# A change to a kernel

A Trainium2 kernel in raw Bass. Each change is traced through the code before it is run; then its result is given, and at the end why.

## The inputs

From the reference program:

~~~python
kernel_name = 'mk_macaron_d1_jaxref_r8_a52be8'
_drawn_inputs = setup_inputs
def setup_inputs(seed: int=0):
    np.random.seed(seed)
    _w = jnp.asarray
    def _L0_attn_setup():
        import jax, jax.numpy as jnp
        import numpy as np
        E = 256
        H = 3
        key = jax.random.key(seed)
        ks = jax.random.split(key, 6)
        B, N = (4, 256)
        x = jax.random.normal(ks[0], (B, N, E), dtype=jnp.float32)
        Wq = jax.random.normal(ks[1], (H, E, E), dtype=jnp.float32) * 0.02
        Wk = jax.random.normal(ks[2], (H, E, E), dtype=jnp.float32) * 0.02
        Wv = jax.random.normal(ks[3], (H, E, E), dtype=jnp.float32) * 0.02
        fc_w = jax.random.normal(ks[4], (E, E), dtype=jnp.float32) * 0.02
        fc_b = jax.random.normal(ks[5], (E,), dtype=jnp.float32) * 0.02
        return {'x': x, 'Wq': Wq, 'Wk': Wk, 'Wv': Wv, 'fc_w': fc_w, 'fc_b': fc_b}
    _L0_attn_in = _L0_attn_setup()
    def _L0_ffn_setup():
        import jax, jax.numpy as jnp
        import numpy as np
        B, S, H = (1, 128, 256)
        F = 128
        E = 16
        K = 2
        NS = 1
        ROUTE_SCALE = 1.0
        key = jax.random.key(seed)
        ks = jax.random.split(key, 8)
        def w(k, shape, fan_in):
            return jax.random.normal(k, shape, jnp.float32) * fan_in ** (-0.5)
        return {'hidden_states': jax.random.normal(ks[0], (B, S, H), jnp.float32), 'gate_w': w(ks[1], (H, E), H), 'expert_bias': jnp.zeros((E,), jnp.float32), 'shared_gate_w': w(ks[2], (H, F * NS), H), 'shared_up_w': w(ks[3], (H, F * NS), H), 'shared_down_w': w(ks[4], (F * NS, H), F * NS), 'experts_gate_up': w(ks[5], (E, H, 2 * F), H), 'experts_down': w(ks[6], (E, F, H), F)}
    _L0_ffn_in = _L0_ffn_setup()
    _d = {'L0_attn_x': _L0_attn_in['x'], 'L0_attn_Wq': _L0_attn_in['Wq'], 'L0_attn_Wk': _L0_attn_in['Wk'], 'L0_attn_Wv': _L0_attn_in['Wv'], 'L0_attn_fc_w': _L0_attn_in['fc_w'], 'L0_attn_fc_b': _L0_attn_in['fc_b'], 'L0_ffn_gate_w': _L0_ffn_in['gate_w'], 'L0_ffn_expert_bias': _L0_ffn_in['expert_bias'], 'L0_ffn_shared_gate_w': _L0_ffn_in['shared_gate_w'], 'L0_ffn_shared_up_w': _L0_ffn_in['shared_up_w'], 'L0_ffn_shared_down_w': _L0_ffn_in['shared_down_w'], 'L0_ffn_experts_gate_up': _L0_ffn_in['experts_gate_up'], 'L0_ffn_experts_down': _L0_ffn_in['experts_down']}
    _x0 = _d['L0_attn_x']
    _d['L0_attn_x'] = jax.random.normal(jax.random.fold_in(jax.random.key(seed), 1), (4, 512, 256), dtype=_x0.dtype)
    del _x0
    return _d
def setup_inputs(seed=0):
    import zlib
    import numpy as np
    out = dict(_drawn_inputs(seed))
    spreads = {'L0_ffn_expert_bias': (0.0, 0.1)}
    factors = {'L0_attn_Wq': 8.0,
     'L0_attn_Wk': 8.0,
     'L0_attn_Wv': 6.719,
     'L0_attn_fc_w': 7.094,
     'L0_attn_fc_b': 4.942}
    for name, (base, spread) in spreads.items():
        noise = np.random.default_rng([zlib.crc32(name.encode()), seed]).standard_normal(out[name].shape)
        drawn = base * np.exp(spread * noise) if base else spread * noise
        out[name] = jnp.asarray(drawn.astype(out[name].dtype))
    for name, factor in factors.items():
        out[name] = (out[name] * factor).astype(out[name].dtype)
    return out
~~~

## The kernel

This version passes the check below. Parts that the changes do not touch are left out, as marked.

~~~python
from contextlib import ExitStack
import numpy as np
import concourse.bass as bass
from concourse import mybir
F32 = mybir.dt.float32
F32R = mybir.dt.float32r
F16 = mybir.dt.float16
I32 = mybir.dt.int32
U32 = mybir.dt.uint32
ALU = mybir.AluOpType
ACT = mybir.ActivationFunctionType
AX = mybir.AxisListType.X
P = 128
# ... lines 14 to 19 left out
def macaron(nc, x_in, w_pack, wq, wk, wv, fc_t, fc_b, gate, bias, pack, out):
    B, N, H = x_in.shape
    T = B * N
    NT = T // P
    TB = N // P
    KH = H // P
    NW = w_pack.shape[0]
    E = NW - 1
    F = P
    HEADS = wq.shape[0]
    TOPK = 2
# ... lines 31 to 40 left out
    ROUND = 1.5 * float(P << 23)
    SLOT_TILES = T * TOPK // P + E - 1
    EPS = 1e-5
    WCOLS = KH * 2 * F + H
# ... lines 45 to 48 left out
    BOUNDED = "tile_expert is a count of is_le over E ends, held at E - 1 by a min"
    Q_SCALE = 1.0 / float(np.sqrt(H))
    H_LAG, LAG = 3, 4
    STAGES = 6
    ROWS = 4
# ... lines 54 to 59 left out
    LATE_T = (B - 1) * TB
    FULL_TILES = (LATE_T * TOPK * P - E * (P - 1)) // P + 1
# ... lines 62 to 66 left out
    ROW = H + 16
    SLAB = T + P
# ... lines 69 to 88 left out
    def row_value(n):
        return 16 * (n // ROWS + 1)
# ... lines 91 to 106 left out
    slab_dram = nc.dram_tensor("slab_dram", (E * SLAB + P, ROW), F32, kind="Internal").ap()
# ... lines 108 to 111 left out
    with ExitStack() as ctx:
        def sbuf(name, shape, dt):
            return ctx.enter_context(nc.sbuf_tensor(name, shape, dt))
# ... lines 115 to 119 left out
        w_hi = sbuf("w_hi", [P, NW * WCOLS], F32R)
        w_lo = sbuf("w_lo", [P, NW * WCOLS], F32R)
# ... lines 122 to 138 left out
        stage = sbuf("stage", [P, 2 * WCOLS], F32)
        raw = sbuf("raw", [P, 2048], F32)
# ... lines 141 to 144 left out
        before = sbuf("before", [P, P], F16)
# ... lines 146 to 151 left out
        tile_at = sbuf("tile_at", [P, SLOT_TILES + 1], F32)
        token_no = sbuf("token_no", [P, NT], F32)
        gate_sp = sbuf("gate_sp", [P, 2, KH, E], F32R)
        shift = sbuf("shift", [P, NT], F32)
# ... lines 156 to 160 left out
        minus_half, tile_start, tile_expert = columns[:, 0:TB], columns[:, TB:TB + 1], columns[:, TB + 1:TB + 2]
        top8 = sbuf("top8", [P, NT, 8], F32)
        top8_at = sbuf("top8_at", [P, NT, 8], U32)
# ... lines 164 to 168 left out
        tile_sb = sbuf("tile_sb", [P, TOPK, NT], F32)
        rounded = sbuf("rounded", [P, E + 1], F32)
        unround = sbuf("unround", [P, E + 1], F32)
        ends = sbuf("ends", [P, E + 1], F32)
        tile_le = sbuf("tile_le", [P, E], F32)
        gather_at = sbuf("gather_at", [P, SLOT_TILES + 1], U32)
        reach = sbuf("reach", [P, TOPK, TB, E], F32)
        slab_at = sbuf("slab_at", [P, E], F32)
# ... lines 177 to 183 stand in the diff
        row_max, row_sum, row_inv = (softmax_row[:, i] for i in range(3))
        bank = [ctx.enter_context(nc.psum_tensor(f"bank{i}", [P, BANK], F32)) for i in range(8)]
        fcb_sb = route[:, 6, 0:H]
        stages = [buf[:, i * WCOLS:(i + 1) * WCOLS] for buf in (stage, raw, stage_more) for i in range(2)]
        fold_in = [route[:, 0:4, :].rearrange("p (m k) h -> p m k h", m=2),
                   stage_more[:, 0:1024].rearrange("p (m k h) -> p m k h", m=2, k=KH)]
        late_flat = xn_all[:].rearrange("p t h -> p (t h)")
        late_rows = late_flat[:, 0:TB * ROW].rearrange("p (t w) -> p t w", t=TB)
        xn_late = [raw[:, at:at + H] for at in (2 * WCOLS, 2 * WCOLS + H)]
        pair_buf = stage[:].rearrange("p (i h) -> p i h", i=PAIRS)
        xt32 = [route[:, 4 + i, :].rearrange("p (k n) -> p k n", k=KH) for i in range(2)]
        front_x = [[x_front[:], xT[:, 1], xT[:, 0], g_sp[:]], [xT[:, 0], x_front[:], g_sp[:], xT[:, 1]]]
        shared_h = [xn[:].rearrange("p i h -> p (i h)"), raw[:, 2 * WCOLS:2 * WCOLS + N]]
# ... lines 197 to 200 left out
        first_xn = raw[:, 0:TB * H].rearrange("p (t h) -> p t h", t=TB)
        row_buf = [raw[:, 0:1024].rearrange("p (i h) -> p i h", i=ROWS), stage[:, 0:ROWS * ROW].rearrange("p (i h) -> p i h", i=ROWS)]
        y_buf = [pair_buf, raw[:, 0:Y_BUFS * H].rearrange("p (i h) -> p i h", i=Y_BUFS)]
        zero_rows = stage[:, ROWS * ROW:ROWS * ROW + ROW]
        slab_src = stage[:, 0:TB * ROW].rearrange("p (i h) -> p i h", i=TB)
# ... lines 206 to 208 left out
        h_buf = raw[:, 1792:2048].rearrange("p (i f) -> p i f", i=2)
# ... lines 210 to 212 left out
        e32 = raw[:, 0:2 * N].rearrange("p (i n) -> p i n", i=2)
# ... lines 214 to 221 left out
        expert_at = top8_at[0:1].rearrange("p t k -> p (t k)").bitcast(I32)[:, 0:AT_LOADS * PER_LOAD]
# ... lines 223 to 225 left out
        score, biased, where = tiles_by_expert(0), tiles_by_expert(1), tiles_by_expert(6)
        work = tiles_by_expert(4, TOPK)
        consts = bank[3]
        picks = [bank[2][:].rearrange("p (k t e) -> p k t e", k=TOPK, t=NT), tiles_by_expert(2, TOPK)]
        expert_nos, lane_nos, unrounds = ([consts[:, 0:E], expert_no[:]], [consts[:, E:E + P], lane_no16[:]],
                                          [consts[:, E + P:2 * E + P + 1], unround[:]])
        tiles = [consts[:, 192:192 + TOPK * NT].rearrange("p (k t) -> p k t", k=TOPK)]
        tile_les = [consts[:, 256:256 + E], tile_le[:]]
# ... lines 234 to 250 stand in the diff
            return score_t[1 if r == 1 else b % 2]
        def rank_batch(b):
            return bank[SIDE_BANK if b < B - 1 else FRONT_BANK][:, 0:(TB + 1) * E].rearrange("p (t e) -> p t e", t=TB + 1)
        def o_tile(q):
            return bank[O_BANKS[q // 2]][:, (q % 2) * H:(q % 2 + 1) * H]
        def shared_banks(r, b):
            if r == 1:
                return ((7, 5), (1, 0), (3, 2), (0, 1))[b]
            if b >= EARLY_SHARED:
# ... lines 260 to 289 left out
        s_score, s_choice, s_route = sem("s_score"), sem("s_choice"), sem("s_route")
        s_rank, s_counted, s_packed = sem("s_rank"), sem("s_counted"), sem("s_packed")
# ... lines 292 to 295 left out
        s_row_late = sems("s_row_late", ROWS)
# ... lines 297 to 301 left out
        s_row = sems("s_row", ROWS)
# ... lines 303 to 326 left out
        def side_pieces(u, b, attn_side, ffn_side):
            if b + 1 < B:
                next(attn_side[b + 1], None)
            else:
                next(ffn_side[b], None)
        def side_pieces_late(u, b, ffn_side):
            if b > 0:
                next(ffn_side[b], None)
        def pe_program():
# ... lines 336 to 356 left out
            def prev_turn(t):
                nonlocal bank7_prev
# ... lines 359 to 369 left out
            def prev_front(b):
                nonlocal bank7_score
# ... lines 372 to 420 left out
            def shared_gu(r, b):
# ... lines 422 to 437 left out
                elif r == 1 and b == 1:
                    pe.wait_ge(s_xt_lo, BASE[1] + FULL_TILES)
                elif r == 1 and b == 2:
                    pe.wait_ge(s_act, BASE[1] + FULL_TILES)
# ... lines 442 to 494 left out
            def pack_experts(r):
                pe.wait_ge(s_counted, r + 1)
                pe.matmul(packed, tile_expert, ident[:, 0:AT_LOADS * PER_LOAD], start=True, stop=True,
                          skip_group_check=True).then_inc(s_packed, 1)
            def pack_table(late):
                pe.wait_ge(s_counted, 2 + late)
# ... lines 501 to 566 left out
            def ffn(r, between, lo=0, hi=NI):
# ... lines 568 to 583 left out
                for s in range(lo, hi + LAG):
# ... lines 585 to 596 left out
                    if s < hi:
                        pe.wait_ge((s_row_late if r == 1 else s_row)[s % ROWS], row_value(s))
# ... lines 599 to 605 left out
                        turn(bank[XT_BANKS[s % 2]], row_buf[r][:, s % ROWS, 0:H]).then_inc(s_xt, 1)
# ... lines 607 to 797 left out
        def act_program():
# ... lines 799 to 1080 left out
            ffn(1, late_front, 0, FULL_TILES, late_score_front)
            shared_hi(1, 1)
            shared_hi(1, 2)
            ffn(1, lambda s: None, FULL_TILES)
# ... lines 1085 to 1089 left out
        def dve_program():
            routed = 0
            def chained(instruction):
                nonlocal routed
                routed += 1
                instruction.then_inc(s_route, 1)
                dve.wait_ge(s_route, routed)
            def split_weight(n):
                cols = slice(order[n] * WCOLS, (order[n] + 1) * WCOLS)
                dve.wait_ge(s_whi, LOADED.index(n) + 1)
                dve.tensor_tensor(w_lo[:, cols], stages[PLACE[n]], w_hi[:, cols].bitcast(F32),
                                  ALU.subtract).then_inc(s_wlo_dve, 1)
# ... lines 1102 to 1117 left out
            def norm_rows(dst, t):
                return dve.tensor_scalar(dst, x_sb[:, t, :], moments[:, t, 0:1], rstd[:, t:t + 1], ALU.subtract,
                                         ALU.mult)
# ... lines 1121 to 1140 left out
            def front_lo(r, n):
# ... lines 1142 to 1144 left out
                dve.tensor_tensor(x[:, 1], bank[n % 2 if r == 0 else LATE_T_BANKS[half]][:].rearrange("p (k n) -> p k n", k=KH), x[:, 0].bitcast(F32),
                                  ALU.subtract).then_inc(s_pair_lo, 1)
            def shared_mul(r, b):
# ... lines 1148 to 1151 left out
                dve.tensor_tensor(up, up, shared_gated(r, b), ALU.mult).then_inc(s_smul, 1)
            def shared_lo(r, b):
                dve.wait_ge(s_shi, r * B + b + 1)
                dve.tensor_tensor(shared_turned(r, b)[:, 1], bank[shared_banks(r, b)[1]][:], shared_turned(r, b)[:, 0].bitcast(F32),
                                  ALU.subtract).then_inc(s_slo, 1)
            def shared_sink(r, b, halves=(0, 1)):
                c = r * B + b
                for half in halves:
# ... lines 1160 to 1166 left out
                    dve.scalar_tensor_tensor(out=rows, in0=bank[shared_y_banks(r, b)[half]][:].rearrange("p (i h) -> p i h", i=2), scalar=0.5,
                                             in1=rows, op0=ALU.mult, op1=ALU.add).then_inc(s_ssink, 1)
            def choose(r, t0, t1):
                n = t1 - t0
                nonlocal routed
# ... lines 1172 to 1186 left out
                dve.tensor_tensor(biased[:, t0:t1], scores, bias_sb[:].unsqueeze(1).to_broadcast([P, n, E]),
                                  ALU.add).then_inc(s_biased, 1)
                dve.wait_ge(s_biased, done)
                for t in range(t0, t1):
                    dve.max(top8[:, t, :], biased[:, t, :]).then_inc(s_route, 1)
                    routed += 1
                yield
                dve.wait_ge(s_route, routed)
                for t in range(t0, t1):
                    dve.max_index(top8_at[:, t, :], top8[:, t, :], biased[:, t, :]).then_inc(s_route, 1)
                    routed += 1
                if r == 1 and t1 == NT:
                    yield
                dve.wait_ge(s_route, routed)
                for k in range(TOPK):
# ... lines 1202 to 1204 left out
                    dve.tensor_tensor(dst, expert_nos[r].unsqueeze(1).to_broadcast([P, n, E]),
                                      top8_at[:, t0:t1, k:k + 1].to_broadcast([P, n, E]), ALU.is_equal).then_inc(
                                          s_route, 1)
                    routed += 1
                dve.wait_ge(s_route, routed)
                dve.tensor_tensor(choice[:, t0:t1], picks[r][:, 0, t0:t1],
                                  second[:, t0:t1] if r == 0 else picks[r][:, 1, t0:t1], ALU.add).then_inc(s_choice, 1)
                if r == 0:
                    dve.tensor_copy(picks[r][:, 1, t0:t1], second[:, t0:t1]).then_inc(s_route, 1)
                    routed += 1
                yield
            def slab_rows(b):
                nonlocal routed
                t0, t1 = b * TB, (b + 1) * TB
                ranks = rank_batch(b)
                dve.wait_ge(s_rank, 3 + b)
                dve.tensor_tensor(here, ranks[:, 0:TB, :], slab_to[:].unsqueeze(1).to_broadcast([P, TB, E]),
                                  ALU.add).then_inc(s_route, 1)
                routed += 1
                dve.wait_ge(s_route, routed)
                chained(dve.tensor_tensor(slab_to[:], slab_to[:], ranks[:, TB, :], ALU.add))
                if b == B - 1:
                    yield
                chained(dve.tensor_tensor(reach[:], picks[1][:, :, t0:t1], here.unsqueeze(1).to_broadcast([P, TOPK, TB, E]),
                                          ALU.mult))
                chained(dve.tensor_reduce(addr[:, :, t0:t1], reach[:], AX, ALU.add))
                dve.tensor_copy(addr_i[:, :, t0:t1], addr[:, :, t0:t1]).then_inc(s_addr, 1)
                yield
# ... lines 1233 to 1236 left out
                norm_rows(slab_src[:, t % TB, 0:H], t).then_inc(s_again, 1)
            def slab_side(u, b, late):
                t = SLAB_NORM.get((b, u % PER_BATCH * 2 + late))
                if t is not None:
                    row_again(t)
            def tile_table(late):
                if late:
                    dve.tensor_scalar(zero_at[:], slab_to[:], token_no[:, 0:1], None, ALU.add).then_inc(s_zero_at, 1)
# ... lines 1245 to 1304 stand in the diff
            def write_table(late):
                experts_at, rows_at, n = TABLE[late]
                src = bank[FRONT_BANK if late else SIDE_BANK][0:1, TABLE_AT:TABLE_AT + 2 * n]
                dve.wait_ge(s_packed, 2 + late)
                dve.tensor_scalar(table[0:1, experts_at:experts_at + n], src[:, 0:n], float(WCOLS), None, ALU.mult).then_inc(
                    s_route, 1)
                nonlocal routed
                routed += 1
                dve.wait_ge(s_route, routed)
                dve.tensor_scalar(table[0:1, rows_at:rows_at + n], src[:, n:2 * n], float(P),
                                  float(E * SLAB), ALU.mult, ALU.min).then_inc(s_experts, 1)
            def slots(r):
                nonlocal routed
                dve.wait_ge(s_rank, 2)
                chained(dve.tensor_scalar(rounded[:, 1:], rank[:, NT, :], (P + 1) / 2.0, ROUND, ALU.max, ALU.add))
                chained(dve.tensor_tensor_scan(ends[:], unrounds[r], rounded[:], 0.0, ALU.add, ALU.add))
                chained(dve.tensor_tensor(where, rank[:, 0:NT, :], starts.unsqueeze(1).to_broadcast([P, NT, E]),
                                          ALU.add))
                chained(dve.tensor_tensor(work, picks[r], where.unsqueeze(1).to_broadcast([P, TOPK, NT, E]), ALU.mult))
                chained(dve.tensor_reduce(slot[:], work, AX, ALU.add))
                chained(dve.tensor_scalar(tiles[r], slot[:], (1 - P) / 2.0, ROUND, ALU.add, ALU.add))
                chained(dve.scalar_tensor_tensor(out=lane[:], in0=tiles[r], scalar=ROUND, in1=slot[:],
                                                 op0=ALU.subtract, op1=ALU.subtract))
            def count_experts(r):
                chained(dve.tensor_scalar(tile_les[r], end, tile_start, None, ALU.is_le))
                chained(dve.tensor_reduce(counted[r], tile_les[r], AX, ALU.add))
                dve.tensor_scalar(tile_expert, counted[r], float(E - 1), None, ALU.min).then_inc(s_counted, 1)
            def pick_tiles(r):
# ... lines 1333 to 1339 left out
                dve.tensor_tensor(pick_tile[:], tile_at[:].unsqueeze(1).unsqueeze(1).to_broadcast(shape),
                                  tiles[r].rearrange("p k t -> p t k").unsqueeze(3).to_broadcast(shape),
                                  ALU.is_equal).then_inc(s_tile_at, 1)
            def scale_tokens(r):
                dve.wait_ge(s_tile_at, r + 1)
                flat = pick_tile[:].rearrange("p t k n -> p t (k n)")
                dve.tensor_tensor(flat, flat, token_no[:].unsqueeze(2).to_broadcast([P, NT, TOPK * (SLOT_TILES + 1)]),
                                  ALU.mult).then_inc(s_token, 1)
            def pick_lanes(r, c):
                shape = [P, CHUNK // TOPK, TOPK, P]
                t0, t1 = c * CHUNK // TOPK, (c + 1) * CHUNK // TOPK
                dve.tensor_tensor(
                    pick_lane[:, c * CHUNK:(c + 1) * CHUNK, :].rearrange("p (t k) l -> p t k l", k=TOPK),
                    lane_nos[r].unsqueeze(1).unsqueeze(1).to_broadcast(shape),
                    lane[:, :, t0:t1].rearrange("p k t -> p t k").unsqueeze(3).to_broadcast(shape),
                    ALU.is_equal).then_inc(s_lane, 1)
            def experts(r):
# ... lines 1357 to 1359 left out
                dve.tensor_scalar(expert_at, packed, float(WCOLS), None, ALU.mult).then_inc(s_experts, 1)
            def indexed(r):
                dve.wait_ge(s_inv, r + 1)
                dve.tensor_copy(gather_at[:], index).then_inc(s_indexed, 1)
            def routing_weights(r, t0, t1):
# ... lines 1365 to 1369 left out
                chained(dve.tensor_tensor(work[:, :, t0:t1], picks[r][:, :, t0:t1],
                                          score[:, t0:t1].unsqueeze(1).to_broadcast([P, TOPK, t1 - t0, E]), ALU.mult))
                chained(dve.tensor_reduce(weight[:, :, t0:t1], work[:, :, t0:t1], AX, ALU.add))
# ... lines 1373 to 1378 left out
                for k in range(TOPK):
                    m = dve.scalar_tensor_tensor(out=weight[:, k, t0:t1], in0=weight[:, k, t0:t1], scalar=0.5,
                                                 in1=total, op0=ALU.mult, op1=ALU.mult)
                m.then_inc(s_weights, 1)
                yield
            def fold_split(n):
# ... lines 1385 to 1387 left out
                dve.scalar_tensor_tensor(out=dst[:, 1, head],
                                         in0=bank[FRONT_BANK][:, 0:KH * H].rearrange("p (k h) -> p k h", k=KH),
                                         scalar=scale, in1=dst[:, 0, head].bitcast(F32), op0=ALU.mult,
                                         op1=ALU.subtract).then_inc(s_fold_lo, 1)
            def combine(t):
                for k in range(TOPK):
# ... lines 1394 to 1401 left out
                    dve.scalar_tensor_tensor(out=x_sb[:, t, :], in0=pair_buf[:, n % PAIRS, :],
                                             scalar=weight[:, k, t:t + 1], in1=x_sb[:, t, :], op0=ALU.mult,
                                             op1=ALU.add).then_inc(s_comb, 1)
            def combine_two(t0):
                for k in range(TOPK):
                    for t in (t0, t0 + 1):
# ... lines 1408 to 1414 left out
                        dve.scalar_tensor_tensor(out=x_sb[:, t, :], in0=late_pair[:, t, k, :],
                                                 scalar=weight[:, k, t:t + 1], in1=x_sb[:, t, :], op0=ALU.mult,
# ... lines 1417 to 1427 left out
            def first_lo(n):
                at = slice(n * PAIR, (n + 1) * PAIR)
                dve.wait_ge(s_first_hi, n + 1)
                dve.tensor_tensor(xT[:, 0, 1, :, at],
                                  bank[FIRST_T_BANKS[n]][:].rearrange("p (k n) -> p k n", k=KH),
                                  xT[:, 0, 0, :, at].bitcast(F32), ALU.subtract).then_inc(s_first_lo, 1)
# ... lines 1434 to 1451 left out
            def attn_front(b):
# ... lines 1453 to 1462 left out
                for q in range(TB + 1):
                    t = b * TB + q
                    if q > 0:
                        dve.wait_ge(s_attn_hi, t - TB)
                        dve.tensor_tensor(xT[:, b % 2, 1, :, (q - 1) * P:q * P],
                                          bank[SIDE_BANK][:, 0:KH * P].rearrange("p (k n) -> p k n", k=KH),
                                          xT[:, b % 2, 0, :, (q - 1) * P:q * P].bitcast(F32),
                                          ALU.subtract).then_inc(s_attn_lo, 1)
# ... lines 1471 to 1476 left out
            def keep_id(j):
                row = row_buf[1][:, j % ROWS, :]
                dve.wait_ge(s_row_late[j % ROWS], row_value(j))
                dve.tensor_scalar(tile_id[:, j % (TOPK * NT):j % (TOPK * NT) + 1], row[:, H + 1:H + 2], float(j),
                                  row[:, H:H + 1], ALU.mult, ALU.add).then_inc(s_id, 1)
            def ffn(r, between, lo=0, hi=NI, mid=lambda s: None):
                base = BASE[r]
                xt_ring = xt_rings[r]
                for s in range(lo, hi + LAG):
# ... lines 1486 to 1488 left out
                    if lo <= v < hi:
                        dve.wait_ge(s_hT_hi, base + v + 1)
                        dve.tensor_tensor(ht_rows[:, v % 2, 1], bank[HT_BANK][:, 0:P],
                                          ht_rows[:, v % 2, 0].bitcast(F32), ALU.subtract).then_inc(s_hT_lo, 1)
                    if s < hi:
                        dve.wait_ge(s_xt_hi, base + s + 1)
                        dve.tensor_tensor(xt_ring[:, s % 3, 1],
                                          bank[XT_BANKS[s % 2]][:, 0:KH * P].rearrange("p (k n) -> p k n", k=KH),
                                          xt_ring[:, s % 3, 0].bitcast(F32), ALU.subtract).then_inc(s_xt_lo, 1)
                    mid(s)
                    if lo <= g < hi:
                        dve.wait_ge(s_silu, base + g + 1)
                        dve.tensor_tensor(h_buf[:, g % 2, :], h_buf[:, g % 2, :], bank[GU_BANKS[g % 2]][:, F:GU],
                                          ALU.mult).then_inc(s_act, 1)
                    between(s)
            def split_g_lo(b, h, f):
                n = (b * HEADS + h) * 2 + f
                dve.wait_ge(s_g_hi, n + 1)
                dve.tensor_tensor(g_sp[:, 1, f, :], bank[g_bank(b, h, f)][:], g_sp[:, 0, f, :].bitcast(F32),
                                  ALU.subtract).then_inc(s_g_lo, 1)
# ... lines 1509 to 1518 left out
                        dve.wait_ge(s_o, w + 1)
                    dve.tensor_tensor(x_sb[:, t, :], x_sb[:, t, :], o_tile(q), ALU.add).then_inc(s_mix_add, 1)
            def measure(b):
                for t in range(b * TB, (b + 1) * TB):
                    dve.wait_ge(s_mix_add, t + 1)
                    norm_stats(2, t)
                norm_scale(2, b)
            def previous_front(b):
# ... lines 1527 to 1534 stand in the diff
                    yield
                yield from choose(1, (b - 1) * TB, b * TB)
# ... lines 1537 to 1544 stand in the diff
                    yield
                    write_table(False)
                    next(rest)
                    yield
                    next(rest)
                    yield
            def back_lo(b):
                x = front_x[1][b]
                dve.wait_ge(s_back_hi, b + 1)
                dve.tensor_tensor(x[:, 1], x[:, 1].bitcast(F32), x[:, 0].bitcast(F32), ALU.subtract).then_inc(s_back_lo, 1)
            def late_front():
# ... lines 1556 to 1564 left out
                run(slab_rows(B - 1))
# ... lines 1566 to 1568 left out
                yield from tile_table(True)
# ... lines 1570 to 1591 left out
            chained(dve.tensor_scalar(slab_at[:], expert_no[:], float(SLAB), None, ALU.mult))
            chained(dve.tensor_copy(slab_to[:], slab_at[:]))
            chained(dve.tensor_scalar(tile_at[:], tile_at[:], float(P), ROUND, ALU.mult, ALU.add))
            chained(dve.tensor_copy(expert_nos[0], expert_no[:]))
            chained(dve.tensor_copy(lane_nos[0], lane_no16[:]))
            chained(dve.tensor_copy(unrounds[0], unround[:]))
# ... lines 1598 to 1601 left out
            dve.tensor_tensor(gate_sp[:, 1], gate_raw[:], gate_sp[:, 0].bitcast(F32), ALU.subtract).then_inc(s_gate_lo, 1)
# ... lines 1603 to 1630 left out
            def between1(s):
# ... lines 1632 to 1635 left out
                if s - 1 in FOLD_STEPS:
                    fold_split(next(folded))
# ... lines 1638 to 1646 left out
            for u, b, h, m, early, late, nxt in attention_units():
# ... lines 1648 to 1651 left out
                dve.tensor_reduce(row_max[:, i, :], bank[S_BANKS[i]][:], AX, ALU.max, negate=True).then_inc(s_max, 1)
# ... lines 1653 to 1665 left out
                dve.scalar_tensor_tensor(out=v_sp[:, i, 1, :], in0=bank[V_BANK][:, 0:H], scalar=row_inv[:, i, :],
                                         in1=v_sp[:, i, 0, :].bitcast(F32), op0=ALU.mult,
                                         op1=ALU.subtract).then_inc(s_v_lo, 1)
# ... lines 1669 to 1677 left out
            def between2(s):
                next(late_side)
                late_shared(s)
            ffn(1, between2, 0, FULL_TILES, late_score_front)
            shared_lo(1, 2)
            shared_sink(1, 1)
            def open_late(s):
                if s == FULL_TILES:
                    shared_sink(1, 2, (0,))
            def open_mid(s):
                if s == FULL_TILES + 1:
                    shared_sink(1, 2, (1,))
            ffn(1, open_late, FULL_TILES, mid=open_mid)
# ... lines 1691 to 1701 left out
        def pool_program():
# ... lines 1703 to 1707 left out
            pool.iota(tile_start, [[0, 1]], base=0, channel_multiplier=P, allow_small_or_imprecise_dtypes=True)
# ... lines 1709 to 1725 left out
            def split_weight(n):
                cols = slice(order[n] * WCOLS, (order[n] + 1) * WCOLS)
                pool.wait_ge(s_whi, LOADED.index(n) + 1)
                pool.tensor_tensor(w_lo[:, cols], stages[PLACE[n]], w_hi[:, cols].bitcast(F32),
                                   ALU.subtract).then_inc(s_wlo_pool, 1)
# ... lines 1731 to 1738 left out
            def front_rstd(b):
# ... lines 1740 to 1742 left out
                pool.tensor_scalar(shift[:, cols], moments[:, cols, 0], -1.0, None, ALU.mult).then_inc(s_front_neg, 1)
# ... lines 1744 to 1747 left out
                pool.tensor_tensor(shift[:, cols], shift[:, cols], rstd[:, cols], ALU.mult).then_inc(s_front_rstd, 1)
# ... lines 1749 to 1785 left out
            def slab_side(u, b, late):
# ... lines 1787 to 1789 left out
                if at == ZEROS_AT:
# ... lines 1791 to 1794 left out
                    pool.memset(zero_rows[:, H + 1:H + 2], float(P)).then_inc(s_zeros, 1)
            def back_lo(b):
                x = front_x[1][b]
                pool.wait_ge(s_back_hi, b + 1)
                pool.tensor_tensor(x[:, 1], x[:, 1].bitcast(F32), x[:, 0].bitcast(F32), ALU.subtract).then_inc(
# ... lines 1800 to 1828 left out
            def load(n):
# ... lines 1830 to 1836 left out
                if n >= ROWS:
                    pool.wait_ge(s_xt, n - ROWS + 1)
                pool.indirect_dma_start(row_buf[0][:, n % ROWS, :], None, xn_dram,
                                        bass.IndirectOffsetOnAxis(ap=gather_at[:, n:n + 1], axis=0)).then_inc(
# ... lines 1841 to 1862 left out
            for u, b, h, m, early, late, nxt in attention_units():
# ... lines 1864 to 1869 left out
                pool.tensor_tensor(e_sp[:, i, 1, :], e32[:, i, :], e_sp[:, i, 0, :].bitcast(F32),
                                   ALU.subtract).then_inc(s_e_lo, 1)
# ... lines 1872 to 1883 left out
        def sp_program():
# ... lines 1885 to 1933 left out
            def load_row(n, rows):
# ... lines 1935 to 1949 left out
                if n >= ROWS:
                    sp.wait_ge(s_xt, BASE[1] + n - ROWS + 1)
                    sp.wait_ge(s_id, n - ROWS + 1)
                sp.dma_start(row_buf[1][:, n % ROWS, :], slab_dram[bass.ds(rows["at"][i % PER_LOAD], P), :]).then_inc(
                    s_row_late[n % ROWS], 16)
            def clear_rest():
                sp.wait_ge(s_zero_at, 1)
                sp.wait_ge(s_zeros, 3)
                sp.dma_start(slab_dram[E * SLAB:E * SLAB + P, :], zero_rows).then_inc(s_zero, 16)
# ... lines 1959 to 2079 left out
~~~

## The check

Each version is built for the chip and then run in the instruction-level simulator with its race detector on. The run must end, and the outputs must be finite and agree with the reference within bounds. A version can fail by a data race, a semaphore race, a deadlock, NaN or inf, wrong values, a read of memory that it has not written, or a refusal by the build. The simulator fills memory that was never written with NaN and refuses most reads of bytes that still belong to an earlier tile.

## Change 1, to the kernel above

~~~diff
--- before.py
+++ after.py
@@ -177,7 +177,7 @@
         slab_to = sbuf("slab_to", [P, E], F32)
         zero_at = sbuf("zero_at", [P, E], I32)
         pair_id = sbuf("pair_id", [P, TOPK * NT + 1], F32)
-        list_ends = sbuf("list_ends", [P, 2 * E + 1], F32)
+        full_cap = sbuf("full_cap", [P, 1], F32)
         table = sbuf("table", [P, sum(t[2] for t in TABLE) * 2], I32)
         tile_of = sbuf("tile_of", [P, 4], F32)
         softmax_row = sbuf("softmax_row", [P, 3, 2, 1], F32)
@@ -234,17 +234,19 @@
         counted = [consts[:, 280:281], tile_expert]
         second = tiles_by_expert(2)
         starts, end = ends[:, 0:E], ends[:, 1:E + 1]
-        LISTED = 2 * E
+        CLASSES = B - 1
+        LISTED = B * E
         TABLE_AT = 2 * P
-        fixed = top8[:].rearrange("p t k -> p (t k)")
-        list_step = fixed[:, 0:2 * LISTED].rearrange("p (i n) -> p i n", i=2)
-        fixed_at = top8_at[:].rearrange("p t k -> p (t k)").bitcast(F32)
         tile_id = slot_i[:].rearrange("p k t -> p (k t)")
-        list_le = fixed_at[:, 0:LISTED]
-        list_part = fixed_at[:, LISTED:3 * LISTED].rearrange("p (i n) -> p i n", i=2)
-        list_first, slab_full = tile_at[:, 0:LISTED + 1], shift[:]
-        gather_f = gather_at[:].bitcast(F32)
-        full_neg, in_full = gather_f[:, 0:E + 1], gather_f[:, E + 1:2 * E + 1]
+        list_step = raw[:, 2 * WCOLS:2 * WCOLS + 2 * LISTED].rearrange("p (i n) -> p i n", i=2)
+        list_part = raw[:, 2 * WCOLS + 2 * LISTED:2 * WCOLS + 4 * LISTED].rearrange("p (i n) -> p i n", i=2)
+        spare = stage[:, (ROWS + 1) * ROW:]
+        list_first, list_ends = spare[:, 0:LISTED + 1], spare[:, LISTED + 1:2 * LISTED + 2]
+        full_neg, slab_full = spare[:, 2 * LISTED + 2:2 * LISTED + E + 3], shift[:]
+        class_to = tile_at[:, 0:CLASSES * E]
+        list_len, capped = (top8[:].rearrange("p t k -> p (t k)")[:, i * CLASSES * E:(i + 1) * CLASSES * E] for i in range(2))
+        held = list_le = top8_at[:].rearrange("p t k -> p (t k)").bitcast(F32)[:, 0:LISTED]
+        by_class = "p (c e) -> p c e"
         def logits_t(r, b):
             return bank[4 + b % 2 if r == 0 else 6][0:E, :]
         def late_score(r, b):
@@ -1245,60 +1247,77 @@
                     chained(dve.scalar_tensor_tensor(out=rounded[:, 1:], in0=slab_to[:], scalar=(P - 1) / 2.0,
                                                      in1=slab_at[:], op0=ALU.add, op1=ALU.subtract))
                     chained(dve.tensor_scalar(rounded[:, 1:], rounded[:, 1:], ROUND, None, ALU.add))
-                    chained(dve.tensor_tensor_scan(list_ends[:, E:], rounded[:], full_neg, 0.0, ALU.add, ALU.add))
-                    chained(dve.tensor_tensor(list_first[:, E:LISTED], slab_full, list_ends[:, E:2 * E], ALU.subtract))
-                    yield
-                    chained(dve.tensor_tensor(list_step[:, 1], list_first[:, 1:], list_first[:, 0:LISTED], ALU.subtract))
-                    chained(dve.tensor_scalar(list_le, list_ends[:, 1:], tile_of[:, 2:3], None, ALU.is_le))
-                    chained(dve.tensor_tensor(list_part, list_step, list_le.unsqueeze(1).to_broadcast([P, 2, LISTED]),
-                                              ALU.mult))
-                    chained(dve.tensor_reduce(tile_of[:, 0:2], list_part, AX, ALU.add))
-                    dve.tensor_scalar(tile_of[:, 1:2], tile_of[:, 1:2], tile_of[:, 3:4], 1.0 / P, ALU.add,
-                                      ALU.mult).then_inc(s_counted, 1)
+                    chained(dve.tensor_tensor_scan(list_ends[:, CLASSES * E:], rounded[:], full_neg, 0.0, ALU.add, ALU.add))
+                    chained(dve.tensor_tensor(list_first[:, CLASSES * E:LISTED], slab_full, list_ends[:, CLASSES * E:LISTED], ALU.subtract))
+                    yield
+                    look_up(LISTED)
                     yield
                     return
-                chained(dve.scalar_tensor_tensor(out=rounded[:, 1:], in0=slab_to[:], scalar=(1 - P) / 2.0,
+                chained(dve.scalar_tensor_tensor(out=slab_full, in0=slab_to[:], scalar=(1 - P) / 2.0,
                                                  in1=slab_at[:], op0=ALU.add, op1=ALU.subtract))
-                chained(dve.tensor_scalar(rounded[:, 1:], rounded[:, 1:], ROUND, None, ALU.add))
-                chained(dve.tensor_tensor_scan(ends[:], unround[:], rounded[:], 0.0, ALU.add, ALU.add))
-                chained(dve.tensor_scalar(ends[:], ends[:], float(FULL_TILES * P), None, ALU.min))
-                yield
-                chained(dve.tensor_scalar(tile_of[:, 2:3], tile_start, float((FULL_TILES - 1) * P), None, ALU.min))
-                chained(dve.tensor_scalar(tile_le[:, 0:E - 1], ends[:, 1:E], tile_of[:, 2:3], None, ALU.is_le))
-                chained(dve.tensor_reduce(tile_of[:, 0:1], tile_le[:, 0:E - 1], AX, ALU.add))
-                chained(dve.tensor_tensor(tile_le[:, 0:E - 1], tile_le[:, 0:E - 1], ends[:, 1:E], ALU.mult))
-                chained(dve.tensor_reduce(tile_of[:, 3:4], tile_le[:, 0:E - 1], AX, ALU.max))
-                chained(dve.tensor_scalar(tile_of[:, 3:4], tile_of[:, 2:3], tile_of[:, 3:4], 1.0 / P, ALU.subtract,
-                                          ALU.mult))
-                dve.scalar_tensor_tensor(out=tile_of[:, 1:2], in0=tile_of[:, 0:1], scalar=float(SLAB // P),
-                                         in1=tile_of[:, 3:4], op0=ALU.mult, op1=ALU.add).then_inc(s_counted, 1)
-                yield
+                chained(dve.tensor_scalar(slab_full, slab_full, ROUND, None, ALU.add))
+                chained(dve.tensor_scalar(slab_full, slab_full, -ROUND, None, ALU.add))
+                chained(dve.tensor_tensor(capped.rearrange(by_class, e=E), class_to.rearrange(by_class, e=E),
+                                          slab_full.unsqueeze(1).to_broadcast([P, CLASSES, E]), ALU.min))
+                yield
+                dve.tensor_copy(list_len[:, 0:E], capped[:, 0:E]).then_inc(s_route, 1)
+                dve.tensor_tensor(list_len[:, E:], capped[:, E:], capped[:, 0:2 * E], ALU.subtract).then_inc(s_route, 1)
+                dve.memset(list_ends[:, 0:1], 0.0).then_inc(s_route, 1)
+                dve.tensor_tensor(list_first[:, E:CLASSES * E].rearrange(by_class, e=E), capped[:, 0:2 * E].rearrange(by_class, e=E),
+                                  slab_at[:].unsqueeze(1).to_broadcast([P, CLASSES - 1, E]), ALU.add).then_inc(s_route, 1)
+                dve.tensor_copy(list_first[:, 0:E], slab_at[:]).then_inc(s_route, 1)
+                dve.tensor_scalar(tile_of[:, 2:3], tile_start, float((FULL_TILES - 1) * P), None, ALU.min).then_inc(s_route, 1)
+                nonlocal routed
+                routed += 6
+                dve.wait_ge(s_route, routed)
+                chained(dve.tensor_tensor_scan(list_ends[:, 1:CLASSES * E + 1], list_len,
+                                               full_cap[:].to_broadcast([P, CLASSES * E]), 0.0, ALU.add, ALU.min))
+                chained(dve.tensor_tensor(list_first[:, 0:CLASSES * E], list_first[:, 0:CLASSES * E], list_ends[:, 0:CLASSES * E],
+                                          ALU.subtract))
+                chained(dve.tensor_tensor(tile_of[:, 3:4], tile_of[:, 2:3], list_first[:, 0:1], ALU.add))
+                yield
+                look_up(CLASSES * E - 1)
+                yield
+            def look_up(n):
+                chained(dve.tensor_tensor(list_step[:, 1, 0:n], list_first[:, 1:n + 1], list_first[:, 0:n], ALU.subtract))
+                chained(dve.tensor_scalar(list_le[:, 0:n], list_ends[:, 1:n + 1], tile_of[:, 2:3], None, ALU.is_le))
+                chained(dve.tensor_tensor(list_part[:, :, 0:n], list_step[:, :, 0:n],
+                                          list_le[:, 0:n].unsqueeze(1).to_broadcast([P, 2, n]), ALU.mult))
+                chained(dve.tensor_reduce(tile_of[:, 0:2], list_part[:, :, 0:n], AX, ALU.add))
+                dve.tensor_scalar(tile_of[:, 1:2], tile_of[:, 1:2], tile_of[:, 3:4], 1.0 / P, ALU.add,
+                                  ALU.mult).then_inc(s_counted, 1)
+            def count_class(b):
+                to = class_to[:, b * E:(b + 1) * E]
+                chained(dve.scalar_tensor_tensor(out=to, in0=slab_to[:], scalar=(P - 1) / 2.0, in1=slab_at[:],
+                                                 op0=ALU.add, op1=ALU.subtract))
+                chained(dve.tensor_scalar(to, to, ROUND, None, ALU.add))
+                chained(dve.tensor_scalar(to, to, -ROUND, None, ALU.add))
             def list_rest():
-                chained(dve.scalar_tensor_tensor(out=rounded[:, 1:], in0=slab_to[:], scalar=(P - 1) / 2.0,
-                                                 in1=slab_at[:], op0=ALU.add, op1=ALU.subtract))
-                chained(dve.tensor_scalar(rounded[:, 1:], rounded[:, 1:], ROUND, None, ALU.add))
-                dve.tensor_scalar(full_neg, rounded[:], -1.0, None, ALU.mult).then_inc(s_route, 1)
-                dve.scalar_tensor_tensor(out=slab_full, in0=rounded[:, 1:], scalar=-ROUND, in1=slab_at[:],
-                                         op0=ALU.add, op1=ALU.add).then_inc(s_route, 1)
-                dve.memset(list_step[:, 0], 1.0).then_inc(s_route, 1)
                 nonlocal routed
-                routed += 3
-                yield
-                chained(dve.tensor_tensor(in_full, ends[:, 1:], ends[:, 0:E], ALU.subtract))
-                chained(dve.tensor_tensor(rounded[:, 1:], rounded[:, 1:], in_full, ALU.subtract))
-                chained(dve.tensor_scalar(rounded[:, 0:1], rounded[:, 0:1], float(FULL_TILES * P), None, ALU.add))
-                dve.tensor_tensor_scan(list_ends[:, 0:E + 1], unround[:], rounded[:], 0.0, ALU.add,
-                                       ALU.add).then_inc(s_route, 1)
-                dve.tensor_tensor(list_first[:, 0:E], slab_at[:], in_full, ALU.add).then_inc(s_route, 1)
+                chained(dve.tensor_tensor(list_len, list_ends[:, 1:CLASSES * E + 1], list_ends[:, 0:CLASSES * E], ALU.subtract))
+                chained(dve.tensor_reduce(held[:, 0:E], list_len.rearrange("p (c e) -> p e c", e=E), AX, ALU.add))
+                dve.tensor_tensor(held[:, E:].rearrange(by_class, e=E), class_to.rearrange(by_class, e=E),
+                                  held[:, 0:E].unsqueeze(1).to_broadcast([P, CLASSES, E]), ALU.max).then_inc(s_route, 1)
+                dve.memset(list_ends[:, 0:1], float(FULL_TILES * P)).then_inc(s_route, 1)
                 routed += 2
                 yield
                 dve.wait_ge(s_route, routed)
-                dve.tensor_tensor(list_first[:, 0:E], list_first[:, 0:E], list_ends[:, 0:E], ALU.subtract).then_inc(s_route, 1)
-                dve.tensor_scalar(rounded[:, 0:1], list_ends[:, E:E + 1], ROUND, None, ALU.add).then_inc(s_route, 1)
-                dve.memset(list_step[:, 0, E - 1:E], float(1 - E)).then_inc(s_route, 1)
-                dve.memset(list_step[:, 0, LISTED - 1:], 0.0).then_inc(s_route, 1)
+                dve.tensor_tensor(list_len, held[:, E:], held[:, 0:CLASSES * E], ALU.subtract).then_inc(s_route, 1)
+                dve.tensor_tensor(list_first[:, 0:CLASSES * E].rearrange(by_class, e=E), held[:, 0:CLASSES * E].rearrange(by_class, e=E),
+                                  slab_at[:].unsqueeze(1).to_broadcast([P, CLASSES, E]), ALU.add).then_inc(s_route, 1)
+                dve.tensor_tensor(slab_full, held[:, CLASSES * E:], slab_at[:], ALU.add).then_inc(s_route, 1)
+                dve.tensor_scalar(full_neg[:, 1:], held[:, CLASSES * E:], -1.0, -ROUND, ALU.mult, ALU.add).then_inc(s_route, 1)
+                dve.memset(full_neg[:, 0:1], -ROUND).then_inc(s_route, 1)
                 dve.tensor_scalar(tile_of[:, 2:3], tile_start, float(FULL_TILES * P), None, ALU.add).then_inc(s_route, 1)
-                routed += 5
+                routed += 6
+                dve.wait_ge(s_route, routed)
+                chained(dve.tensor_tensor_scan(list_ends[:, 1:CLASSES * E + 1], list_len,
+                                               full_cap[:].to_broadcast([P, CLASSES * E]), float(FULL_TILES * P), ALU.add, ALU.max))
+                yield
+                dve.tensor_tensor(list_first[:, 0:CLASSES * E], list_first[:, 0:CLASSES * E], list_ends[:, 0:CLASSES * E],
+                                  ALU.subtract).then_inc(s_route, 1)
+                dve.tensor_scalar(rounded[:, 0:1], list_ends[:, CLASSES * E:CLASSES * E + 1], ROUND, None, ALU.add).then_inc(s_route, 1)
+                routed += 2
                 dve.wait_ge(s_route, routed)
                 chained(dve.tensor_tensor(tile_of[:, 3:4], tile_of[:, 2:3], list_first[:, 0:1], ALU.add))
                 yield
@@ -1527,8 +1546,6 @@
                 yield
                 yield
                 measure(b - 1)
-                if b == B - 1:
-                    chained(dve.memset(list_first[:, LISTED:], 2.0 * E * SLAB))
                 yield
                 yield from prev_front(b - 1)
                 if b == B - 1:
@@ -1537,8 +1554,17 @@
                 if b == B - 1:
                     yield
                     yield
-                yield from slab_rows(b - 1)
+                run_to_last = slab_rows(b - 1)
+                next(run_to_last)
+                count_class(b - 1)
+                yield
                 if b == B - 1:
+                    chained(dve.memset(full_cap[:], float(FULL_TILES * P)))
+                    chained(dve.memset(list_first[:, LISTED:], 2.0 * E * SLAB))
+                    chained(dve.memset(list_step[:, 0], 1.0))
+                    for c in range(1, B):
+                        chained(dve.memset(list_step[:, 0, c * E - 1:c * E], float(1 - E)))
+                    chained(dve.memset(list_step[:, 0, LISTED - 1:], 0.0))
                     yield from tile_table(False)
                     rest = list_rest()
                     next(rest)
~~~

### Trace

1. Hunks in order.
   - Hunk 1 replaces `list_ends` [P,33] with `full_cap` [P,1].
   - Hunk 2 sets `CLASSES`=3, `LISTED`=64 and `TABLE_AT` as before. It puts `list_step` and `list_part` in `raw`, and `list_first`, `list_ends` and `full_neg` in `stage`. `class_to` goes in `tile_at`, `list_len`/`capped` in `top8`, and `held`=`list_le` in `top8_at`.
   - Hunk 3 rewrites `tile_table` and `list_rest`, and adds `look_up` and `count_class`. It touches `s_route`, `s_counted`, `rounded`, `tile_of` and `shift`.
   - Hunk 4 drops a memset after `measure`.
   - Hunk 5 calls `count_class(b - 1)` after `slab_rows`, and does the constant memsets at b=3.

2. Sizes. E=16, P=128, TB=4, NT=16, WCOLS=768, ROW=272, SLAB=2176. FULL_TILES=(3072-2032)//128+1=9, so the cap is 1152 rows. `SLOT_TILES`=47, so `tile_at` has 48 columns and `class_to` takes exactly 48. `spare` starts at 5*272=1360 and has 176 columns: `list_first` 0:65, `list_ends` 65:130, `full_neg` 130:147. All fit. In `raw`, `list_step` is 1536:1664 and `list_part` 1664:1792, and `h_buf` begins at 1792. Space shrinks by 32 words.

3. Do live users share `stage` 1360:1536? `row_buf[1]` and `slab_src` end at 1088 and `zero_rows` ends at 1360. Only `pair_buf` and the weight stages cover the rest. `pair_buf` overlaps `slab_src`, which is refilled during attention, so its first-FFN use must be over by then. During `ffn(1)` it would overlap `row_buf[1]`. No printed line puts a writer there in the interval.

4. Do live users share `raw` 1536:1792? `y_buf[1]` covers `Y_BUFS * H`; `pair_buf` has 1536/256=6 rows and serves as `y_buf[0]`, so if the ring fits there, y ends by 1536. `e32` ends at 1024. `xn_late` and `shared_h[1]` do cover this range, while `list_step[:, 0]` must live from previous_front(3) to `tile_table(True)`. Their start at 2*WCOLS suits a time when the weight stages fill `raw`. They also cover `h_buf`, so neither can be live freely inside `ffn(1)`. Their using lines are left out, so this risk stays open.

5. `top8` and `top8_at`: `capped` ends at column 96 and `held` at 64. The last batch's `choose` writes t=12..15, columns 96:128, so there is no overlap. Batch 2 uses columns 64:96 and its `choose` has finished before `tile_table(False)`. `tile_at` was last needed by `pick_tiles(0)`, before attention, on the same engine.

6. `shift` as `slab_full` is now written one stage earlier, in `tile_table(False)`. The batch-2 front that might read `shift` must finish first, because the batch-2 ranks waited on by `s_rank` depend on it. The old code kept the same bytes until the late table.

7. `count_class`. ROUND=1.5*2^30 has spacing 128. n=0 gives 63.5, then 0; n=1 gives 64.5, then 128; n=128 gives 191.5, then 128. That is the ceiling. It needs `slab_to` complete: `next(run_to_last)` for b-1<3 runs slab_rows to its only yield, past the chained `slab_to` add. Classes 0, 1 and 2 are filled at b=1, 2 and 3. The table's (1-P)/2 form gives the floor: 127 gives 63.5, then 0; 128 gives 64.5, then 128.

8. Early table. `capped[c]`=min(ceil n_c, floor n_3). `list_len` has 16+32 entries. `list_first[:, E:48]` is 2x16, matching `capped[:, 0:2*E]`. Six increments match `routed += 6`. The scan computes min(state+len, 1152). The total floor is at least 1040 and a multiple of 128, so 1152 is reached. `list_step[:, 0]` is 1, with -15 at 15, 31 and 47, and 0 at 63. `look_up(47)` uses indices 0..46: sixteen passed ends give 15-15=0, the first expert of class 1. The row sum telescopes to start+`list_first[i]`, which is slab_at+previous-end+offset. This is correct.

9. `list_rest`. Lengths after the cap are summed per expert. The cut makes a prefix of each expert's rows, so `held[0:16]` is the rows taken. `held[:, E:]`=max(ceil n_c, taken), in 3x16. Increments 2, 6 and 2 match `routed`. `memset(list_ends[:, 0:1])` comes after the chained subtraction that read it. The max scan starts at 1152, so it is a plain running sum. `list_first` becomes slab_at+held[c] less the ends.

10. Late table. `rounded[0]`=end+ROUND and `full_neg[0]`=-ROUND. For the others, ceil+ROUND plus state, then -held-ROUND. All are multiples of 128 below 2^31, hence exact. Width 17 matches `list_ends[:, 48:65]`. `list_first[48:64]` uses `slab_full`=slab_at+held[3]. Column 64 holds the sentinel set by the memset at b=3, and nothing overwrites it. `look_up(64)` reads only written entries, so no NaN enters.

11. Ordering inside. Every producer-reader pair is chained or followed by a wait on `routed`; the Trainium skill's Vector page says that the DRAIN does not make a read after a write safe. The `tile_of[:, 0:2]` rewrite for the late table comes after `write_table(False)` waited on `s_packed`. `tile_of[:, 2:3]` is rewritten earlier, but PE reads only columns 0:2 if `pack_table` takes the result pair; that operand is left out.

12. Python scope and operands. `nonlocal routed` in `tile_table` precedes its first mention there. `look_up` is resolved when called. The broadcast `full_cap` is a step-0 SBUF operand. All start at partition 0, so no quadrant mismatch.

13. Yields. `slab_rows` gave one yield and is replaced by one. `list_rest` has three, driven by three `next(rest)`. Old `tile_table(False)` had two; the new one has three: after `capped`, after `tile_of[:, 3:4]`, after `look_up`. So `s_counted`, `write_table(False)` and the last rest segment move one side slot later. Could PE block in `pack_table` on `s_counted` while DVE waits for scores that PE issues later? Old DVE counted at slot j and waited for `s_packed` at j+2, so PE's pack lies somewhere up to j+2; now DVE counts at j+1. A pack at j+1 or later is compatible; at j it would depend on how far PE issues ahead. PE's slot is left out.

14. Could the extra yield push the last segment past the end? Batch 3 is stepped by both `side_pieces` and `side_pieces_late`, two slots per unit. The printed yields look fewer than that, though the total cannot be formed.

15. Weighing. The list arithmetic, counts, aliases within `top8`, and widths all hold. The riskiest new access is `list_step` in `raw` 1536:1664 living into `ffn(1)`; the start of `h_buf` at `raw[:, 1792:2048]` closes it only against `h_buf`. The one-slot shift is the next risk, as a deadlock. Neither is shown by printed lines, so a pass is the likelier result.

Verdict before the run: it passes the check (chance of passing: 66 in 100).

### Result

The version passed the check.

## Why change 1 passed

A near version was refused by the build:

~~~text
AssertionError: ran out of SBUF while allocating tensor table (dt.int32[128, 104]); need 416B, have 156B (base=229188, top=229344)
  line 2104, in kernel: macaron(nc, *args, out)
  line 183, in macaron: table = sbuf("table", [P, sum(t[2] for t in TABLE) * 2], I32)
  line 114, in sbuf: return ctx.enter_context(nc.sbuf_tensor(name, shape, dt))
~~~

From that version to this one (the hunks that bear on the fault; 2 others are left out):

~~~diff
--- before.py
+++ after.py
@@ -178,6 +178,4 @@
         zero_at = sbuf("zero_at", [P, E], I32)
         pair_id = sbuf("pair_id", [P, TOPK * NT + 1], F32)
-        list_ends = sbuf("list_ends", [P, B * E + 1], F32)
-        class_to = sbuf("class_to", [P, (B - 1) * E], F32)
         full_cap = sbuf("full_cap", [P, 1], F32)
         table = sbuf("table", [P, sum(t[2] for t in TABLE) * 2], I32)
@@ -244,8 +242,9 @@
         list_part = raw[:, 2 * WCOLS + 2 * LISTED:2 * WCOLS + 4 * LISTED].rearrange("p (i n) -> p i n", i=2)
         spare = stage[:, (ROWS + 1) * ROW:]
-        list_first, list_le = spare[:, 0:LISTED + 1], spare[:, LISTED + 1:2 * LISTED + 1]
-        full_neg, slab_full = spare[:, 2 * LISTED + 1:2 * LISTED + E + 2], shift[:]
+        list_first, list_ends = spare[:, 0:LISTED + 1], spare[:, LISTED + 1:2 * LISTED + 2]
+        full_neg, slab_full = spare[:, 2 * LISTED + 2:2 * LISTED + E + 3], shift[:]
+        class_to = tile_at[:, 0:CLASSES * E]
         list_len, capped = (top8[:].rearrange("p t k -> p (t k)")[:, i * CLASSES * E:(i + 1) * CLASSES * E] for i in range(2))
-        held = top8_at[:].rearrange("p t k -> p (t k)").bitcast(F32)[:, 0:LISTED]
+        held = list_le = top8_at[:].rearrange("p t k -> p (t k)").bitcast(F32)[:, 0:LISTED]
         by_class = "p (c e) -> p c e"
         def logits_t(r, b):
~~~

The tightest place is SBUF space. The near version allocated `list_ends` (65 × 4 = 260 B) and `class_to` (48 × 4 = 192 B) as tensors of their own, and its build stopped at `table`: 416 B needed, 156 B free. This version makes both views: `list_ends` in `spare`, columns 65:130 of 176, and `class_to = tile_at[:, 0:CLASSES * E]`, exactly the 48 columns of `tile_at`. That frees 452 B, so 608 B stand before `table`. After `table`, `tile_of` (16 B) and `softmax_row` (24 B), 152 B remain, if nothing is padded. Dropping only `class_to` would give 348 B, too little. Dropping only `list_ends` would give exactly 416 B, with nothing left for `tile_of` (not run).

The views must not clash. `zero_rows` ends at column 1360, where `spare` begins. `list_le` moves out of `spare` onto the bytes of `held`. The last reads of `held` are chained or waited for before `look_up` writes `list_le`. The limit on bytes comes from the message; the view bounds come from the code. That no omitted user holds those bytes is supported only by the simulator pass.

On a chip. No chip run of this version is shown, and a pass in the simulator leaves that open.

The trace in hindsight. The deciding step is 2: it adds up the views (147 of 176 columns in `spare`, 48 of 48 in `tile_at`) and finds "Space shrinks by 32 words", that is 128 B less than the passing kernel. It did not show how little room there was, which only the near run's message gives. Recounted, one sentence is false. Step 11 has `tile_of[:, 2:3]` rewritten earlier than the wait on `s_packed`, but that rewrite stands in the second segment of `list_rest`, which `previous_front` steps only after `write_table(False)` has waited, so no guess about the columns that PE reads is needed. Steps 3, 4, 6, 13 and 14 rested on left-out lines: the lifetimes of `pair_buf`, `xn_late`, `shared_h[1]` and `shift`, the PE slot of `pack_table`, and the number of side slots. The pass settles these doubts for the simulator: no race, no deadlock from the extra `yield`, and the last segment of `list_rest` runs early enough to give right values.

To carry over. When a change turns per-class tables into views of older buffers in a nearly full SBUF, add up the bytes of each tensor allocated or avoided, then check each view's columns and lifetime against the buffer's other names.
